# Decoder layer: biased self-attention, skewed relative cross-attention, expert feed-forward

A Trainium2 kernel in raw Bass, and a series of changes to it. Each change is traced through the code, then its result is given.

For each batch row the kernel runs self-attention over `PAIRS` head pairs, then cross-attention over `QUADS` groups of four heads; an expert feed-forward block follows. The sync queue moves data, the tensor queue does the matmuls, and the scalar, vector and gpsimd queues do the exponentials, maxima and masking, all ordered by explicit semaphore counts. The self-attention bias comes from `lines_d`, copied to 128 rows per head in `rows_d` and loaded skewed into `table[i]`. In cross-attention each of the `XT` = 32 tiles per quad has a relative term that goes from PSUM to `relb`, out to `skew_d` and back skewed into `skw`. `rel_copied`, `rel_stored`, `rel_buf_free` and `skew_free` pass the four `relb` and four `skw` buffers round, while `LEAD` and `LAG` set how far each stage runs ahead.

## The inputs

The reference program's inputs, by name, type and shape:

~~~text
x: float32 [4, 1024, 512]
ctx_1024: float32 [4, 1024, 512]
L0_attn_wq: float32 [512, 1024]
L0_attn_wk: float32 [512, 1024]
L0_attn_wv: float32 [512, 1024]
L0_attn_wo: float32 [1024, 512]
L0_attn_rel_emb: float32 [32, 16]
L0_xattn_Wq: float32 [512, 512]
L0_xattn_bq: float32 [512]
L0_xattn_Wk: float32 [512, 512]
L0_xattn_bk: float32 [512]
L0_xattn_Wv: float32 [512, 512]
L0_xattn_bv: float32 [512]
L0_xattn_Er: float32 [1024, 32]
L0_ffn_Wg: float32 [512, 16]
L0_ffn_bg: float32 [16]
L0_ffn_w1: float32 [16, 512, 512]
L0_ffn_b1: float32 [16, 1]
L0_ffn_w2: float32 [16, 512, 512]
L0_ffn_b2: float32 [16, 1]
L0_ffn_w3: float32 [16, 512, 512]
L0_ffn_b3: float32 [16, 1]
~~~

## The kernel

This version passes the check below. Parts that the changes do not touch are left out, as marked.

~~~python
from contextlib import ExitStack
import numpy as np
import concourse.bass as bass
from concourse import mybir
F32 = mybir.dt.float32
F32R = mybir.dt.float32r
U32 = mybir.dt.uint32
ALU = mybir.AluOpType
ACT = mybir.ActivationFunctionType
AX = mybir.AxisListType
P = 128
S, D = 1024, 512
DC = D // P
ST = S // P
HALF = 512
HEADS = 16
DKV = 64
PAIRS = HEADS // 2
INNER = HEADS * DKV
IC = INNER // P
BUCKETS = 32
LINE = 2 * S
TOEP = 2 * S - P
DH = 32
QUADS = HEADS * DH // P
HPQ = P // DH
VW = DH + 2
TP = 2 * ST
QG = 2 * P
XT = HPQ * ST
LEAD = 7
XSCALE = float(DH) ** -0.5
E, TOPK = 16, 128
EPS = 1e-5
BIG = 3.0e38
EXTRA = 2
WXN = 3 * DC * P + EXTRA
def decoder_layer(nc, x, xT, cT, wqkv, wo, rel, onehot, wx, bv, erT, wg, bg, w1, b1, w2, b2, w3, b3,
                  row_base, ident_in, out):
    B = x.shape[0]
    ROWS = B * E
    with ExitStack() as ctx:
        def dram(name, shape):
            return nc.dram_tensor(name, shape, F32, kind="Internal").ap()
        lines_d = dram("lines_d", [HEADS, LINE])
        rows_d = dram("rows_d", [HEADS, P, LINE])
        skew_d = dram("skew_d", [XT, P * S])
        x2_d = dram("x2_d", [B * S, D])
        y_d = dram("y_d", [B * S, D])
        logit_d = dram("logit_d", [B, E, S])
        def sem(name):
            return ctx.enter_context(nc.semaphore(name))
        psum = ctx.enter_context(nc.psum_tensor("psum", [P, 8, HALF], F32))
        SLOT = [psum[:, 0:2, :].rearrange("p a n -> p (a n)"), psum[:, 2:4, :].rearrange("p a n -> p (a n)")]
        PT = [psum[:, 4, :], psum[:, 5, :]]
        OB = [psum[:, 6, :], psum[:, 7, :]]
        const_loaded = sem("const_loaded")
        line_made = sem("line_made")
        line_copied = sem("line_copied")
        line_stored = sem("line_stored")
        ones_set = sem("ones_set")
        xt_loaded = sem("xt_loaded")
        xr_loaded = sem("xr_loaded")
        wo_loaded = sem("wo_loaded")
        ct_loaded = sem("ct_loaded")
        w_loaded = sem("w_loaded")
        wx_loaded = sem("wx_loaded")
        table_loaded = [sem("table_a_loaded"), sem("table_b_loaded")]
        xt_free = sem("xt_free")
        w_free = sem("w_free")
        wx_free = sem("wx_free")
        wo_free = sem("wo_free")
        ct_free = sem("ct_free")
# ... lines 74 to 84 left out
        er_ready = sem("er_ready")
        q_split = sem("q_split")
        k_split = sem("k_split")
        q_stacked = [sem(f"q_stacked{i}") for i in range(HPQ)]
        k_stacked = [sem(f"k_stacked{i}") for i in range(HPQ)]
        slot_read = sem("slot_read")
        probs_scaled = sem("probs_scaled")
# ... lines 92 to 116 left out
        def sbp(name, shape, dt=F32):
            return ctx.enter_context(nc.sbuf_tensor(name, shape, dt))
# ... lines 119 to 132 left out
        def sb(name, shape, dt=F32):
            return attn.enter_context(nc.sbuf_tensor(name, shape, dt))
# ... lines 135 to 143 left out
        table = [sb("table_a", [P, TOEP]), sb("table_b", [P, TOEP])]
        stack = sb("stack", [P, 2 * HPQ, S], F32R)
        vt = sb("vt", [P, ST, 2, P], F32R)
        vx = sb("vx", [P, ST, HPQ, VW])
        sc = [sb(f"sc{i}", [P, S]) for i in range(4)]
        nmax = sb("nmax", [P, 4])
        ptx = [sc[3], sb("ptx", [P, S])]
        pts = sb("pts", [P, 4, ST, QG], F32R)
        pt_hi, pt_lo = ([pts[:, 2 * part + i, :, :] for i in range(2)] for part in range(2))
        o_low = sb("o_low", [P, 2, QG])
        psums = sb("psums", [P, 4])
        pinv = sb("pinv", [P, 4])
        big = sb("big", [P, IC, S])
        relb = [big[:, i, :] for i in range(4)]
        skw = [big[:, 4 + i, :] for i in range(4)]
        er_stack = sb("er_stack", [P, S], F32R)
        bv_sb = sb("bv_sb", [P, D])
        rx = sb("rx", [P, 2])
        lg = sc[1][0:E, :]
        er_raw = sc[1]
        q_hi, q_lo = (table[i][:, 0:S].bitcast(F32R) for i in range(2))
        k_hi, k_lo = (pts[:, i, 0:4, :].rearrange("p a n -> p (a n)") for i in range(2))
        HI, LO = (slice(0, DKV), slice(DKV, P)), (slice(DKV, P), slice(0, DKV))
        q_st = [stack[:, h, :] for h in range(2)]
        kh_st = [stack[:, 2 + h, :] for h in range(2)]
        kl_st = [stack[:, 4 + h, :] for h in range(2)]
        rel_sb = sc[0][0:BUCKETS, 0:HEADS]
        onehot_sb = big[0:BUCKETS, 0:2, :].rearrange("p a n -> p (a n)").rearrange("p (c n) -> p c n", c=4)
        line_sb = big[0:HEADS, 2:4, :].rearrange("p a n -> p (a n)").rearrange("p (c n) -> p c n", c=4)
        block = attn.enter_context(nc.Block())
        def width(t):
            return P * (t + 1)
        def wide_before(i):
            return (ST - 4) * (i // ST) + max(0, i % ST - 4)
        OX, REL = OB[0][:, 0:VW], OB[1]
        CONSTS = [(ident[:, :], ident_in), (wg_sb[:, :, :], wg.rearrange("(c p) e -> p c e", p=P)),
                  (bg_sb[:, :], bg.rearrange("(e a) -> e a", a=1)),
                  (bias1[:, :], b1.rearrange("e a -> a e").to_broadcast([P, E])),
                  (bias2[:, :], b2.rearrange("e a -> a e").to_broadcast([P, E])),
                  (bias3[:, :], b3.rearrange("e a -> a e").to_broadcast([P, E])),
                  (base_sb[:, :], row_base), (bv_sb[:, :], bv.rearrange("(a d) -> a d", a=1).to_broadcast([P, D])),
                  (rel_sb, rel), (onehot_sb, onehot.rearrange("b (c n) -> b c n", c=4))] + \
                 [(er_raw[DH * i:DH * i + DH, :], erT) for i in range(HPQ)]
        NCONST = 16 * len(CONSTS)
        @block.sync
        def _(sp):
            with nc.allow_non_contiguous_dma(reason="small constants"):
                for dst, src in CONSTS:
                    sp.dma_start(dst, src).then_inc(const_loaded, 16)
            sp.wait_ge(line_copied, 1)
            sp.dma_start(lines_d, line_sb.rearrange("h c n -> h (c n)")).then_inc(line_stored, 16)
            sp.wait_ge(line_stored, 16)
            for h in range(HEADS):
                sp.dma_start(rows_d[h], lines_d[h:h + 1, :].to_broadcast([P, LINE])).then_inc(line_stored, 16)
            sp.wait_ge(line_stored, 16 * (HEADS + 1))
            for free in (xt_free, w_free, wx_free, *table_free):
                sp.sem_inc(free, 1)
            sp.sem_inc(wo_free, QUADS)
            sp.sem_inc(skew_free, 4)
            with sp.Fori(0, B) as b:
                sp.wait_ge(xt_free, 1)
                sp.sem_inc(xt_free, -1)
                sp.dma_start(xt[:, :, :], xT[bass.ds(b, 1), :, :].rearrange("a p n -> (a p) n")
                             .rearrange("p (c n) -> p c n", c=DC)).then_inc(xt_loaded, 16)
                sp.dma_start(xr[:, :, :], x[bass.ds(b, 1), :, :].rearrange("a (t p) d -> p (a t) d", p=P)
                             ).then_inc(xr_loaded, 16)
                sp.wait_ge(wo_free, QUADS)
                sp.sem_inc(wo_free, -QUADS)
                sp.dma_start(wo_sb, wo.rearrange("(c p) n -> p c n", p=P)).then_inc(wo_loaded, 16)
                with sp.Fori(0, PAIRS) as hp:
                    sp.wait_ge(w_free, 1)
                    sp.sem_inc(w_free, -1)
                    sp.dma_start(w_all[:, 0:3 * DC * P],
                                 wqkv[bass.ds(hp, 1), :, :].rearrange("a p n -> (a p) n")
                                 ).then_inc(w_loaded, 16)
                    for i in range(2):
                        sp.wait_ge(table_free[i], 1)
                        sp.sem_inc(table_free[i], -1)
                        base = rows_d[bass.ds(2 * hp + i, 1), :, :].rearrange("a p n -> a (p n)")
                        skewed = base[:, P - 1:P - 1 + P * (LINE - 1)].rearrange("a (p n) -> (a p) n", n=LINE - 1)
                        sp.dma_start(table[i][:, :], skewed[:, 0:TOEP]).then_inc(table_loaded[i], 16)
                sp.wait_ge(ct_free, 1)
                sp.sem_inc(ct_free, -1)
                sp.dma_start(ct, cT[bass.ds(b, 1), :, :].rearrange("a p n -> (a p) n")
                             .rearrange("p (c n) -> p c n", c=DC)).then_inc(ct_loaded, 16)
                with sp.Fori(0, QUADS) as qd:
                    sp.wait_ge(wx_free, 1)
                    sp.sem_inc(wx_free, -1)
                    sp.dma_start(wx_sb[:, :], wx[bass.ds(qd, 1), :, :].rearrange("a p n -> (a p) n")
                                 ).then_inc(wx_loaded, 16)
                    for split, parts, at, stacked in ((q_split, (q_hi, q_lo, q_hi, q_lo), 0, q_stacked),
                                                      (k_split, (k_hi, k_hi, k_lo, k_lo), HPQ, k_stacked)):
                        sp.wait_ge(split, 1)
                        sp.sem_inc(split, -1)
                        for h in range(HPQ):
                            for r, part in enumerate(parts):
                                sp.dma_start(stack[DH * r:DH * r + DH, at + h, :].bitcast(F32),
                                             part[DH * h:DH * h + DH, :].bitcast(F32)
                                             ).then_inc(stacked[h], 16)
                    LAG = 3
                    for i in range(XT + LAG):
                        if i < XT:
                            w = width(i % ST)
                            sp.wait_ge(rel_copied, i + 1)
                            sp.dma_start(skew_d[i, 0:P * w].rearrange("(p n) -> p n", n=w),
                                         relb[i % 4][:, 0:w]).then_inc(rel_stored[i % 4], 16)
                        j = i - LAG
                        if j >= 0:
                            w = width(j % ST)
                            sp.wait_ge(rel_stored[j % 4], 16 * (j // 4 + 1))
                            sp.sem_inc(rel_buf_free, 1)
                            sp.wait_ge(skew_free, j + 1)
                            skewed = skew_d[j, P - 1:P - 1 + P * (w - 1)].rearrange("(p n) -> p n", n=w - 1)
                            src = bass.AP(tensor=skewed.tensor, offset=skewed.offset, ap=[[w - 1, P], [1, w]])
                            sp.dma_start(skw[j % 4][:, 0:w], src).then_inc(skew_loaded[j % 4], 16)
                    sp.sem_inc(rel_copied, -XT)
                    sp.sem_inc(skew_free, -XT)
                    for i in range(4):
                        sp.sem_inc(rel_stored[i], -16 * (XT // 4))
                sp.wait_ge(x2_ready, 1)
                sp.sem_inc(x2_ready, -1)
                for dst in (x2_d, y_d):
                    sp.dma_start(dst[bass.ds(b * S, S), :].rearrange("(t p) d -> p t d", p=P), xr[:, :, :]
                                 ).then_inc(x2_stored, 16)
                sp.wait_ge(logits_out, 1)
                sp.sem_inc(logits_out, -1)
                sp.dma_start(logit_d[bass.ds(b, 1), :, :].rearrange("a e n -> (a e) n"), lg
                             ).then_inc(x2_stored, 16)
                sp.wait_ge(x2_stored, 48)
                sp.sem_inc(x2_stored, -48)
        @block.gpsimd
        def _(pool):
            pool.memset(vx[:, :, :, DH:VW], 1.0).then_inc(ones_set, 1)
            with pool.Fori(0, B) as b:
                with pool.Fori(0, PAIRS):
                    for k in range(TP):
                        pool.wait_ge(sums_inverted, k + 1)
                        pool.tensor_scalar(sc[k % 4][:, :], sc[k % 4][:, :], pinv[:, k % 4:k % 4 + 1], 1.0,
                                           ALU.mult, ALU.mult).then_inc(probs_scaled, 1)
                    pool.sem_inc(sums_inverted, -TP)
                with pool.Fori(0, QUADS) as qd:
                    for i in range(XT):
                        t = i % ST
                        pool.wait_ge(skew_loaded[i % 4], 16 * (i // 4 + 1))
                        last = skw[i % 4][:, P * t:P * t + P]
                        pool.affine_select(out=last, in_=last, compare_op=ALU.is_ge, fill=-BIG, base=0,
                                           pattern=[[-1, P]], channel_multiplier=1).then_inc(masked, 1)
                    for i in range(4):
                        pool.sem_inc(skew_loaded[i], -16 * (XT // 4))
        @block.scalar
        def _(act):
            def exp_tile(k, buf, n, skewed=False, sums=None):
                act.wait_ge(max_ready, k + 1)
                if skewed:
                    act.sem_inc(skew_free, 1)
                act.activation(sc[buf][:, 0:n], sc[buf][:, 0:n], ACT.Exp, bias=nmax[:, buf:buf + 1],
                               scale=-1.0, accum_out=sums).then_inc(probs_ready, 1)
            def root_of_variance():
                act.wait_ge(var_ready, 1)
                act.sem_inc(var_ready, -1)
                act.activation(root[:, :], veps[:, :], ACT.Sqrt).then_inc(root_ready, 1)
            def even_transposes():
                for t in range(0, ST, 2):
                    act.wait_ge(pt_for_act, t // 2 + 1)
                    act.copy(xt[:, :, P * t:P * t + P], PT[0].rearrange("p (c n) -> p c n", c=DC)
                             ).then_inc(pt_by_act, 1)
                act.sem_inc(pt_for_act, -(ST // 2))
            act.wait_ge(line_made, 1)
            act.copy(line_sb, psum[0:HEADS, 0:4, :]).then_inc(line_copied, 1)
            act.sem_inc(rel_buf_free, 4)
            act.wait_ge(const_loaded, NCONST)
            with act.Fori(0, B):
                with act.Fori(0, PAIRS):
                    act.wait_ge(proj_for_act, 1)
                    for h in range(2):
                        ins = act.copy(q_st[h][HI[h], :], SLOT[0][HI[h], :])
                    ins.then_inc(hi_ready, 1)
                    act.wait_ge(proj_for_act, 2)
                    for h in range(2):
                        for where in (HI[h], LO[h]):
                            ins = act.copy(kh_st[h][where, :], SLOT[1][HI[h], :])
                    ins.then_inc(hi_ready, 1)
                    for n in range(2):
                        act.wait_ge(proj_for_act, 3 + n)
                        for h in range(2):
                            ins = act.copy(vt[:, 4 * n:4 * n + 4, h, HI[h]],
                                           PT[n].rearrange("p (t h d) -> p t h d", t=4, h=2)[:, :, h, :])
                        ins.then_inc(hi_ready, 1)
                    act.sem_inc(proj_for_act, -4)
                    for k in range(TP + 5):
                        if k >= 6 and k % 2 == 0:
                            g = (k - 6) // 2
                            h = g // 4
                            act.wait_ge(o_ready, g + 1)
                            act.copy(o_low[HI[h], g % 2, :], OB[g % 2][LO[h], 0:QG]).then_inc(o_low_copied, 1)
                        if 3 <= k < TP + 3:
                            j = k - 3
                            q = P * (j % 2)
                            for half in range(2):
                                act.wait_ge(pt_for_act, 2 * j + half + 1)
                                act.copy(pt_hi[j // 2 % 2][:, 4 * half:4 * half + 4, q:q + P],
                                         PT[half].rearrange("p (c n) -> p c n", c=4)).then_inc(pt_hi_ready, 1)
                        if k < TP:
                            exp_tile(k, k % 4, S, sums=psums[:, k % 4:k % 4 + 1])
                            if k < 3:
                                act.sem_inc(slot_read, 1)
                            if k % ST == ST - 1:
                                act.sem_inc(table_free[k // ST], 1)
                    act.sem_inc(max_ready, -TP)
                    act.sem_inc(pt_for_act, -2 * TP)
                    act.sem_inc(o_ready, -TP // 2)
                root_of_variance()
                even_transposes()
                with act.Fori(0, QUADS):
                    for n, hi in enumerate((q_hi, k_hi)):
                        act.wait_ge(proj_for_act, n + 1)
                        act.activation(hi, SLOT[n], ACT.Identity, bias=wx_sb[:, WXN - 2 + n:WXN - 1 + n]
                                       ).then_inc(hi_ready, 1)
                    act.sem_inc(proj_for_act, -2)
                    def copy_rel(i, n):
                        m = min(HALF, width(i % ST) - n)
                        if i >= XT or m <= 0:
                            return
                        act.wait_ge(rel_ready, i + wide_before(i) + n // HALF + 1)
                        if n == 0:
                            act.wait_ge(rel_buf_free, i + 1)
                        act.copy(relb[i % 4][:, n:n + m], REL[:, 0:m]).then_inc(evac_by_act, 1)
                    for i in range(LEAD):
                        copy_rel(i, 0)
                        copy_rel(i, HALF)
                    for i in range(XT + 2):
                        copy_rel(i + LEAD, 0)
                        if i < XT:
                            exp_tile(i, i % 3, width(i % ST), skewed=True)
                        copy_rel(i + LEAD, HALF)
                        j = i - 2
                        if j >= 0 and j % ST >= 4:
                            w = width(j % ST)
                            act.wait_ge(pt_for_act, wide_before(j) + 1)
                            act.copy(ptx[j % 2][:, HALF:w], PT[1][:, 0:w - HALF]).then_inc(pt_by_act, 1)
                    act.sem_inc(max_ready, -XT)
                    act.sem_inc(pt_for_act, -wide_before(XT))
                    act.sem_inc(rel_ready, -(XT + wide_before(XT)))
                    act.sem_inc(rel_buf_free, -XT)
                root_of_variance()
                even_transposes()
        @block.vector
        def _(dve):
            def done(ins):
                ins.then_inc(dve_self, 1)
                dve.wait_ge(dve_self, 1)
                dve.sem_inc(dve_self, -1)
            def normalize_rows():
                for t in range(ST):
                    ins = dve.bn_aggr(mv[:, t, :], stats[:, t, :])
                done(ins)
                dve.tensor_scalar(veps[:, :], mv[:, :, 1], EPS, None, ALU.add).then_inc(var_ready, 1)
                dve.wait_ge(root_ready, 1)
                dve.sem_inc(root_ready, -1)
                done(dve.reciprocal(inv[:, :], root[:, :]))
                done(dve.tensor_tensor(inv[:, :], inv[:, :], veps[:, :], ALU.mult))
                done(dve.tensor_tensor(root[:, :], root[:, :], inv[:, :], ALU.add))
                done(dve.tensor_scalar(root[:, :], root[:, :], 0.5, None, ALU.mult))
                done(dve.reciprocal(rstd[:, :], root[:, :]))
                for t in range(ST):
                    dve.tensor_scalar(xr[:, t, :], xr[:, t, :], mv[:, t, 0:1], rstd[:, t:t + 1],
                                      ALU.subtract, ALU.mult).then_inc(norm_ready, 1)
            def odd_transposes():
                for t in range(1, ST, 2):
                    dve.wait_ge(pt_for_dve, t // 2 + 1)
                    dve.tensor_copy(xt[:, :, P * t:P * t + P], PT[1].rearrange("p (c n) -> p c n", c=DC)
                                    ).then_inc(pt_by_dve, 1)
                dve.sem_inc(pt_for_dve, -(ST // 2))
            dve.wait_ge(ones_set, 1)
            dve.wait_ge(const_loaded, NCONST)
            done(dve.tensor_copy(er_stack[:, :], er_raw[:, :]))
            dve.tensor_tensor(er_stack[DKV:P, :], er_raw[DKV:P, :], er_stack[DKV:P, :].bitcast(F32), ALU.subtract
                              ).then_inc(er_ready, 1)
            with dve.Fori(0, B):
                with dve.Fori(0, PAIRS) as hp:
# ... lines 424 to 434 left out
                    for k in range(TP + 5):
# ... lines 436 to 458 left out
                        if 3 <= k < TP + 3:
                            j = k - 3
                            q = P * (j % 2)
                            for half in range(2):
                                dve.wait_ge(pt_hi_ready, 2 * j + half + 1)
                                chunks = slice(4 * half, 4 * half + 4)
                                dve.tensor_tensor(pt_lo[j // 2 % 2][:, chunks, q:q + P],
                                                  PT[half].rearrange("p (c n) -> p c n", c=4),
                                                  pt_hi[j // 2 % 2][:, chunks, q:q + P].bitcast(F32), ALU.subtract
                                                  ).then_inc(pt_by_dve, 1)
                        if k >= 6 and k % 2 == 0:
                            g = (k - 6) // 2
                            h, q = g // 4, QG * (g % 4)
# ... lines 472 to 491 left out
                with dve.Fori(0, QUADS) as qd:
                    for n, (hi, lo) in enumerate(((q_hi, q_lo), (k_hi, k_lo))):
                        dve.wait_ge(hi_ready, n + 1)
                        done(dve.scalar_tensor_tensor(out=lo, in0=SLOT[n], scalar=wx_sb[:, WXN - 2 + n:WXN - 1 + n],
                                                      in1=hi.bitcast(F32), op0=ALU.add, op1=ALU.subtract))
                        dve.sem_inc((q_split, k_split)[n], 1)
                        dve.sem_inc(evac_by_dve, 1)
                    dve.sem_inc(hi_ready, -2)
                    for n in range(2):
                        dve.wait_ge(proj_for_dve, 1 + n)
                        for t in range(4):
                            ins = dve.tensor_tensor(
                                vx[:, 4 * n + t, :, 0:DH],
                                PT[n][:, P * t:P * t + P].rearrange("p (h d) -> p h d", h=HPQ),
                                bv_sb[:, bass.ds(qd * P, P)].rearrange("p (h d) -> p h d", h=HPQ), ALU.add)
                        ins.then_inc(evac_by_dve, 1)
                    dve.sem_inc(proj_for_dve, -2)
                    for i in range(XT + 4):
                        if i < XT:
                            w = width(i % ST)
                            dve.wait_ge(scores_ready, i + 1)
                            dve.wait_ge(masked, i + 1)
# ... lines 514 to 516 left out
                        if i >= 4:
                            j = i - 4
                            h, t = j // ST, j % ST
                            dve.wait_ge(o_ready, j + 1)
                            done(dve.reciprocal(rx[:, j % 2:j % 2 + 1], OX[:, DH:DH + 1]))
                            cols = xr[:, t, bass.ds(qd * P + DH * h, DH)]
                            dve.scalar_tensor_tensor(out=cols, in0=OX[:, 0:DH], scalar=rx[:, j % 2:j % 2 + 1],
                                                     in1=cols, op0=ALU.mult, op1=ALU.add).then_inc(o_free, 1)
                        if 2 <= i < XT + 2:
                            j = i - 2
                            w = min(HALF, width(j % ST))
                            dve.wait_ge(pt_for_dve, j + 1)
                            dve.tensor_copy(ptx[j % 2][:, 0:w], PT[0][:, 0:w]).then_inc(pt_by_dve, 1)
# ... lines 530 to 550 left out
        def _(pe):
# ... lines 552 to 565 left out
            for c in range(4):
                mm = pe.matmul(psum[0:HEADS, c, :], rel_sb, onehot_sb[:, c, :], start=True, stop=True)
            mm.then_inc(line_made, 1)
            pe.wait_ge(ones_set, 1)
            pe.wait_ge(er_ready, 1)
            pe.sem_inc(o_free, 2)
            with pe.Fori(0, B):
                pe.wait_ge(xt_loaded, 16)
                pe.sem_inc(xt_loaded, -16)
                def project_qk(n):
                    if n == 0:
                        pe.wait_ge(w_loaded, 16)
                        pe.sem_inc(w_loaded, -16)
                    for c in range(DC):
                        mm = pe.matmul(psum[:, n, :], w_sb[:, n // 2, c, :],
                                       xt[:, c, HALF * (n % 2):HALF * (n % 2) + HALF], start=(c == 0),
                                       stop=(c == DC - 1))
                    if n % 2 == 1:
                        mm.then_inc(proj_for_act, 1)
                def attend(more):
# ... lines 586 to 592 left out
                    for k in range(TP + 5):
                        if k < TP:
# ... lines 595 to 599 left out
                            for n in range(2):
                                for part in (kh_st[h], kl_st[h]):
                                    mm = pe.matmul(psum[:, 2 * (k % 2) + n, :], q_st[h][:, P * t:P * t + P],
                                                   part[:, HALF * n:HALF * n + HALF], start=part is not kl_st[h],
                                                   stop=part is kl_st[h])
                            mm.then_inc(scores_ready, 1)
                        elif more and k < TP + 4:
                            project_qk(k - TP)
                        if k >= 6 and k % 2 == 0:
                            g = (k - 6) // 2
                            pe.wait_ge(pt_by_dve, 4 * g + 4)
                            pe.wait_ge(o_free, g + 1)
                            for c in range(ST):
                                for part in (pt_hi, pt_lo):
                                    mm = pe.matmul(OB[g % 2][:, 0:QG], vt[:, c, g // 4, :], part[g % 2][:, c, :],
                                                   start=(c == 0 and part is pt_hi),
                                                   stop=(c == ST - 1 and part is pt_lo))
                            mm.then_inc(o_ready, 1)
                        if 3 <= k < TP + 3:
# ... lines 619 to 638 left out
                with pe.Fori(0, PAIRS - 1):
                    attend(True)
                attend(False)
                pe.wait_ge(o_free, 2)
# ... lines 643 to 657 left out
                with pe.Fori(0, QUADS):
                    def project(a, src):
                        for n in range(2):
                            for c in range(DC):
                                mm = pe.matmul(psum[:, 2 * a + n, :], wxw[:, a, c, :],
                                               src[:, c, HALF * n:HALF * n + HALF], start=(c == 0), stop=(c == DC - 1))
                        return mm
                    def relative(i, n):
                        if i >= XT or n >= width(i % ST):
                            return
                        h, t = i // ST, i % ST
                        w, chunk = width(t), i + wide_before(i) + n // HALF
                        if t == 0:
                            pe.wait_ge(q_stacked[h], 64)
                            pe.sem_inc(q_stacked[h], -64)
                        if chunk >= 1:
                            pe.wait_ge(evac_by_act, chunk)
                        if i >= 1 and n == 0:
                            pe.sem_inc(rel_copied, 1)
                        m = min(HALF, w - n)
                        pe.matmul(REL[:, 0:m], stack[:, h, P * t:P * t + P], er_stack[:, S - w + n:S - w + n + m],
                                  start=True, stop=True).then_inc(rel_ready, 1)
                    pe.wait_ge(wx_loaded, 16)
                    pe.sem_inc(wx_loaded, -16)
                    project(0, xt).then_inc(proj_for_act, 1)
                    project(1, ct).then_inc(proj_for_act, 1)
                    for n in range(2):
# ... lines 685 to 689 left out
                        mm.then_inc(proj_for_dve, 1)
                    for i in range(LEAD):
                        relative(i, 0)
                        relative(i, HALF)
                    for i in range(XT + 4):
                        if i + LEAD == XT:
                            pe.wait_ge(evac_by_act, XT + wide_before(XT))
                            pe.sem_inc(evac_by_act, -(XT + wide_before(XT)))
                            pe.sem_inc(rel_copied, 1)
                        if i < XT:
                            h, t = i // ST, i % ST
                            w = width(t)
                            if i == 0:
                                pe.wait_ge(evac_by_dve, 4)
# ... lines 704 to 708 left out
                            if t == 0:
                                pe.wait_ge(k_stacked[h], 64)
                                pe.sem_inc(k_stacked[h], -64)
                            for n in range(0, w, HALF):
                                m = min(HALF, w - n)
                                mm = pe.matmul(SLOT[i % 2][:, n:n + m], stack[:, h, P * t:P * t + P],
                                               stack[:, HPQ + h, n:n + m], start=True, stop=True)
                            mm.then_inc(scores_ready, 1)
                        relative(i + LEAD, 0)
                        if i >= 4:
                            j = i - 4
# ... lines 720 to 728 left out
                            mm.then_inc(o_ready, 1)
                        relative(i + LEAD, HALF)
                        if 2 <= i < XT + 2:
                            j = i - 2
# ... lines 733 to 736 left out
                            for c in range(t + 1):
                                if c == 4 and wide_before(j) >= 1:
                                    pe.wait_ge(pt_by_act, wide_before(j))
                                mm = pe.transpose(PT[c // 4][:, P * (c % 4):P * (c % 4) + P],
# ... lines 741 to 762 left out
        def sf(name, shape, dt=F32):
            return ffn.enter_context(nc.sbuf_tensor(name, shape, dt))
# ... lines 765 to 787 left out
        BANK = [psum[:, i, :] for i in range(8)]
# ... lines 789 to 811 left out
        def store_rows(sp, b):
            sp.wait_ge(fin_ready, b + 1)
            sp.dma_start(out[b].rearrange("(t p) d -> p t d", p=P), fin[b % 2][:, :, :]
                         ).then_inc(fin_stored[b % 2], 16)
        @block2.sync
        def _(sp):
# ... lines 818 to 820 left out
            with sp.Fori(0, E) as e:
                for n, w in enumerate((w1, w2, w3)):
                    sp.wait_ge(we_free[n], 1)
                    sp.sem_inc(we_free[n], -1)
# ... lines 825 to 839 left out
            def gather(e):
                pool.tensor_copy(idx_g[:, :], rows[:, :, bass.ds(e, 1)].rearrange("p b a -> p (b a)")
                                 ).then_inc(idx_copied, 1)
                pool.wait_ge(idx_copied, 1)
                pool.sem_inc(idx_copied, -1)
                for b in range(B):
                    pool.indirect_dma_start(tok[:, b, :], None, x2_d,
                                            bass.IndirectOffsetOnAxis(ap=idx_g[:, b:b + 1], axis=0)
                                            ).then_inc(gathered[b], 16)
# ... lines 849 to 870 left out
        def _(act):
            act.wait_ge(row_max_ready, 1)
            act.activation(pr[:, :], pr[:, :], ACT.Exp, bias=rmax[:, :], accum_out=rsum[:, :]
                           ).then_inc(row_exp_ready, 1)
            for b in range(B):
                act.wait_ge(fin_var, b + 1)
                act.activation(froot[:, b % 2, :], fve[:, b % 2, :], ACT.Sqrt).then_inc(fin_root, 1)
        @block2.vector
        def _(dve):
            def done(ins):
                ins.then_inc(dve_self, 1)
                dve.wait_ge(dve_self, 1)
                dve.sem_inc(dve_self, -1)
# ... lines 884 to 904 left out
            NT = B * P
# ... lines 906 to 947 left out
        def _(pe):
# ... lines 949 to 951 left out
            NT = B * P
# ... lines 953 to 986 left out
_BUCKETS, _FAR = 32, 128
def _bucket_of_distance():
    rel = np.arange(-(S - 1), S + 1)
    n, half = np.abs(rel), _BUCKETS // 2
    exact = half // 2
    far = exact + (np.log(np.maximum(n, 1).astype(np.float32) / np.float32(exact))
                   / np.float32(np.log(_FAR / exact)) * np.float32(half - exact)).astype(np.int32)
    bucket = (rel > 0) * half + np.where(n < exact, n, np.minimum(far, half - 1))
    return (np.arange(_BUCKETS)[:, None] == bucket[None, :]).astype(np.float32)
def kernel(**inputs):
# ... lines 997 to 1000 left out
    def columns(t):
        return t.reshape(nb, S, DC, P).transpose(0, 3, 2, 1).reshape(nb, P, DC * S)
    def chunks(w, groups):
        return w.reshape(DC, P, groups, P).transpose(2, 1, 0, 3)
    wqkv = np.stack([chunks(a[f"attn_w{n}"], PAIRS) for n in "qkv"], 2).reshape(PAIRS, P, 3 * DC * P)
    wx = np.stack([chunks(a[f"xattn_W{n}"].T, QUADS) for n in "qkv"], 2).reshape(QUADS, P, 3 * DC * P)
    bx = np.stack([a[f"xattn_b{n}"].reshape(QUADS, P) for n in "qk"], 2)
    wx = np.concatenate([wx, bx], 2)
    arrays = dict(
# ... lines 1010 to 1016 left out
    for name, v in arrays.items():
        v = np.ascontiguousarray(v)
        feeds[f"{name}_dram"] = v
        aps[name] = nc.dram_tensor(f"{name}_dram", v.shape, mybir.dt.from_np(v.dtype), kind="ExternalInput").ap()
    out = nc.dram_tensor("out_dram", (nb, S, D), F32, kind="ExternalOutput").ap()
# ... lines 1022 to 1025 left out
~~~

## The check

Each version is built for the chip and then run in the instruction-level simulator with its race detector on. The run must end, and the outputs must be finite and agree with the reference within bounds. A version can fail by a data race (a PSUM bank conflict among them), a semaphore race, a deadlock, NaN or inf, wrong values, a read of memory that it has not written, or a refusal by the build. The simulator fills memory that was never written with NaN and refuses most reads of bytes that still belong to an earlier tile.

## Change 1, to the kernel above

~~~diff
--- before.py
+++ after.py
@@ -231,15 +231,19 @@
                     sp.sem_inc(wx_free, -1)
                     sp.dma_start(wx_sb[:, :], wx[bass.ds(qd, 1), :, :].rearrange("a p n -> (a p) n")
                                  ).then_inc(wx_loaded, 16)
-                    for split, parts, at, stacked in ((q_split, (q_hi, q_lo, q_hi, q_lo), 0, q_stacked),
-                                                      (k_split, (k_hi, k_hi, k_lo, k_lo), HPQ, k_stacked)):
-                        sp.wait_ge(split, 1)
-                        sp.sem_inc(split, -1)
-                        for h in range(HPQ):
-                            for r, part in enumerate(parts):
-                                sp.dma_start(stack[DH * r:DH * r + DH, at + h, :].bitcast(F32),
-                                             part[DH * h:DH * h + DH, :].bitcast(F32)
-                                             ).then_inc(stacked[h], 16)
+                    def stack_part(parts, at, h, r, stacked):
+                        sp.dma_start(stack[DH * r:DH * r + DH, at + h, :].bitcast(F32),
+                                     parts[r][DH * h:DH * h + DH, :].bitcast(F32)).then_inc(stacked[h], 16)
+                    k_parts = (k_hi, k_hi, k_lo, k_lo)
+                    sp.wait_ge(q_split, 1)
+                    sp.sem_inc(q_split, -1)
+                    for h in range(HPQ):
+                        for r in range(HPQ):
+                            stack_part((q_hi, q_lo, q_hi, q_lo), 0, h, r, q_stacked)
+                    sp.wait_ge(k_split, 1)
+                    sp.sem_inc(k_split, -1)
+                    for r in range(HPQ):
+                        stack_part(k_parts, HPQ, 0, r, k_stacked)
                     LAG = 3
                     for i in range(XT + LAG):
                         if i < XT:
@@ -247,6 +251,9 @@
                             sp.wait_ge(rel_copied, i + 1)
                             sp.dma_start(skew_d[i, 0:P * w].rearrange("(p n) -> p n", n=w),
                                          relb[i % 4][:, 0:w]).then_inc(rel_stored[i % 4], 16)
+                        h, r = i // ST + 1, i % ST - 3
+                        if h < HPQ and 0 <= r < HPQ:
+                            stack_part(k_parts, HPQ, h, r, k_stacked)
                         j = i - LAG
                         if j >= 0:
                             w = width(j % ST)
@@ -373,8 +380,8 @@
                         copy_rel(i, HALF)
                     for i in range(XT + 2):
                         copy_rel(i + LEAD, 0)
-                        if i < XT:
-                            exp_tile(i, i % 3, width(i % ST), skewed=True)
+                        if 1 <= i < XT + 1:
+                            exp_tile(i - 1, (i - 1) % 3, width((i - 1) % ST), skewed=True)
                         copy_rel(i + LEAD, HALF)
                         j = i - 2
                         if j >= 0 and j % ST >= 4:
~~~

The change stacks only head 0 of `k_parts` before the skew loop, spreads heads 1 to 3 over its iterations, and runs `exp_tile` one iteration later. Two things are to be checked: whether every `k_stacked[h]` reaches 64 without the sync queue first waiting on work behind that head's scores, and whether `skew_free` still rises early enough for the `rel_buf_free` count that `copy_rel(i + LEAD, 0)` awaits.

Head `h` (1 to 3) is stacked where `i // ST + 1 == h` and `i % ST` is 3 to 6, so at steps `8h - 5` to `8h - 2`. Four copies of 16 make the 64 that the tensor queue awaits at its iteration `8h`. Step `8h - 2` needs `rel_copied` at `8h - 1`, raised by `relative(8h - 1, 0)` in tensor iteration `8h - 8`. The last load in front of it, `j = 8h - 6`, needs `skew_free` at `8h - 5`, hence `exp_tile` through tile `8h - 10`. All of this precedes iteration `8h`.

Before `copy_rel(i + 7, 0)`, `exp_tile` has run through tile `i - 2`, so `skew_free` is `4 + (i - 1)`, or 4 at `i` = 0. The copy awaits `rel_buf_free` at `i + 8`: the initial 4 plus releases of tiles 0 to `i + 3`. Release `i + 3` precedes its own `skew_free` wait and follows load `i + 2`, which needs `i + 3`. From `i` = 1 on, supply equals demand. Its store `i + 6` needs `rel_copied` at `i + 7`, which `relative(i + 7, 0)` raises ahead of its matmul. Iteration 32 runs tile 31.

Verdict: it passes the check.

Result: the version passed the check.

## Change 2, to the kernel above

~~~diff
--- before.py
+++ after.py
@@ -310,6 +310,9 @@
                 act.sem_inc(pt_for_act, -(ST // 2))
             act.wait_ge(line_made, 1)
             act.copy(line_sb, psum[0:HEADS, 0:4, :]).then_inc(line_copied, 1)
+            act.wait_ge(line_stored, 16)
+            for h in range(HEADS):
+                act.dma_start(rows_d[h], lines_d[h:h + 1, :].to_broadcast([P, LINE])).then_inc(line_stored, 16)
             act.sem_inc(rel_buf_free, 4)
             act.wait_ge(const_loaded, NCONST)
             with act.Fori(0, B):
~~~

The change has the scalar queue also issue the `HEADS` copies from `lines_d` to `rows_d`, each incrementing `line_stored`, while the sync queue keeps its own. Two things are to be checked: whether the writes of `rows_d` from the two queues are ordered against each other, and whether `line_stored` at `16 * (HEADS + 1)` implies that all writes of `rows_d` have landed before the table loads.

The sync queue issues `sp.dma_start(rows_d[h], ...)` for 16 heads after `sp.wait_ge(line_stored, 16)`. The scalar queue issues 16 copies with the same source and destination after `act.wait_ge(line_stored, 16)`. That count covers only the `lines_d` store, and neither queue waits for a copy of the other before issuing its own. The Trainium skill's DMA page leaves a waited completion semaphore as the only order between two DMAs. Both queues therefore write `rows_d[0]` and every later row unordered, a data race from the scalar queue's first copy.

The wait at `16 * (HEADS + 1)` = 272 was exact for one store and 16 copies. Now 33 DMAs add 16 each, 528 in all, so 272 can consist of the store and eight copies from each queue, with rows 8 to 15 still unwritten. This second fault is met later, because the table loads stand behind that wait while the double writes start at 16. The two writers carry equal bytes, so the double write alone leaves the same values in either order; the short count could let a load read an unwritten row.

Verdict: it fails with a data race.

Result: the version failed with a data race.

~~~text
RaceCondition: Single-core race (core 0)
WRITE(rows_d) without proper synchronization with prior op WRITE(rows_d) that updates line_stored to 32, but this WRITE only waited on line_stored >= 16. Both are SDMA packets (numbered per (queue, engine) ring, over the whole run, in the order their producers registered them): prior is packets on HWDGE queue of SP (qSPDynamicHW) engines 0,1,2,3,4,5,6,7,8,9,10,11,12,13,14,15 (#15 on engine 0); current is packets on HWDGE queue of Activation (qActDynamicHW) engines 0,1,2,3,4,5,6,7,8,9,10,11,12,13,14,15 (#0 on engine 0): different DMA queues, and nothing but a waited semaphore orders packets acr [cut]
[cut]
~~~

## Change 3, on top of change 1

~~~diff
--- before.py
+++ after.py
@@ -192,10 +192,6 @@
                     sp.dma_start(dst, src).then_inc(const_loaded, 16)
             sp.wait_ge(line_copied, 1)
             sp.dma_start(lines_d, line_sb.rearrange("h c n -> h (c n)")).then_inc(line_stored, 16)
-            sp.wait_ge(line_stored, 16)
-            for h in range(HEADS):
-                sp.dma_start(rows_d[h], lines_d[h:h + 1, :].to_broadcast([P, LINE])).then_inc(line_stored, 16)
-            sp.wait_ge(line_stored, 16 * (HEADS + 1))
             for free in (xt_free, w_free, wx_free, *table_free):
                 sp.sem_inc(free, 1)
             sp.sem_inc(wo_free, QUADS)
@@ -216,6 +212,7 @@
                     sp.dma_start(w_all[:, 0:3 * DC * P],
                                  wqkv[bass.ds(hp, 1), :, :].rearrange("a p n -> (a p) n")
                                  ).then_inc(w_loaded, 16)
+                    sp.wait_ge(line_stored, 16 * (HEADS + 1))
                     for i in range(2):
                         sp.wait_ge(table_free[i], 1)
                         sp.sem_inc(table_free[i], -1)
@@ -244,7 +241,7 @@
                     sp.sem_inc(k_split, -1)
                     for r in range(HPQ):
                         stack_part(k_parts, HPQ, 0, r, k_stacked)
-                    LAG = 3
+                    LAG = 2
                     for i in range(XT + LAG):
                         if i < XT:
                             w = width(i % ST)
@@ -317,6 +314,9 @@
                 act.sem_inc(pt_for_act, -(ST // 2))
             act.wait_ge(line_made, 1)
             act.copy(line_sb, psum[0:HEADS, 0:4, :]).then_inc(line_copied, 1)
+            act.wait_ge(line_stored, 16)
+            for h in range(HEADS):
+                act.dma_start(rows_d[h], lines_d[h:h + 1, :].to_broadcast([P, LINE])).then_inc(line_stored, 16)
             act.sem_inc(rel_buf_free, 4)
             act.wait_ge(const_loaded, NCONST)
             with act.Fori(0, B):
~~~

The change moves the `rows_d` copies from the sync queue to the scalar queue, moves the wait for them to just before the table loads, and lowers `LAG` to 2. Two things are to be checked: whether `line_stored` orders the `lines_d` store, the `rows_d` copies and the table loads across both queues, and whether the skew loop's waits can all be met with `LAG` at 2.

The `lines_d` store is issued first and adds 16, and the scalar queue's copies stand behind `act.wait_ge(line_stored, 16)`, so they read a landed `lines_d`. Sixteen copies of 16 then bring the count to 272 = `16 * (HEADS + 1)`, the full total. The Trainium skill's DMA page ties a full count to landed data, so `sp.wait_ge(line_stored, 16 * (HEADS + 1))` passes only after every row is written, whichever queue carried it. The wait lowers nothing, so later trips pass at once. The scalar queue issues its copies before its loop, so it needs no table load to get there.

Load `j` sits at step `j + 2`, after store `j` and before store `j + 4`, the next on `rel_stored[j % 4]`, so that count is exact. `copy_rel(m, 0)` needs the release of tile `m - 4` at step `m - 2`, whose store needs `rel_copied` at `m - 1`; `relative(m, 0)` has already raised it to `m`. With `m = i + 7`, that release follows load `i + 2`, which needs `skew_free` at `i + 3`; `exp_tile` through tile `i - 2` gives at least `4 + (i - 1)`. The last stacking of head `h`, at step `8h - 2`, now follows load `8h - 5`, which needs `skew_free` at `8h - 4` and so `exp_tile` through tile `8h - 9`, ahead of tensor iteration `8h`. Every wait is met.

Verdict: it passes the check.

Result: the version passed the check.

## Change 4, on top of change 3

~~~diff
--- before.py
+++ after.py
@@ -28,7 +28,7 @@
 TP = 2 * ST
 QG = 2 * P
 XT = HPQ * ST
-LEAD = 7
+LEAD = 8
 XSCALE = float(DH) ** -0.5
 E, TOPK = 16, 128
 EPS = 1e-5
~~~

The change raises `LEAD` from 7 to 8, so that the relative-position matmuls and their copies run one tile further ahead of the scores. Two things are to be checked: whether `rel_copied` is still raised for every tile once with the longer lead, and whether `rel_buf_free` can reach the count `copy_rel(i + LEAD, 0)` awaits given the `skew_free` increments already made by `exp_tile`.

`relative` raises `rel_copied` once for each tile from 1: seven times in the lead loop over tiles 0 to 7, then 24 times for tiles 8 to 31. The branch `i + LEAD == XT`, now at `i` = 24, adds the last. That is 32, one per tile, so this count still balances.

`rel_buf_free` starts at 4, and `copy_rel(m, 0)` awaits `m + 1`. In scalar iteration 0 the guard `1 <= i` skips `exp_tile`, and `copy_rel(8, 0)` awaits 9. The sync queue gives that: it releases tiles 0 to 4, since each release precedes its own `skew_free` wait and load 3 needs only the initial 4. It then stands in front of load 4, which needs `skew_free` at 5.

In scalar iteration 1, `copy_rel(9, 0)` awaits 10, so it needs the release of tile 5. That release follows load 4. The fifth `skew_free` count comes from `exp_tile(0)`, which iteration 1 runs after `copy_rel(9, 0)`. The scalar queue waits for the sync queue at 9 of 10, the sync queue waits for the scalar queue at 4 of 5, and neither moves.

Verdict: it deadlocks.

Result: the version deadlocked.

~~~text
DeadlockException: Deadlock detected!
simulate(): machine quiescent with 8 timeline(s) still parked — deadlock:
  Core 0: ACT waits for SP, SP waits for ACT.
  The program has branches, so an instruction said to be still to come may never run.
  Core 0: ACT is stuck at I-818 (TensorCopy, kernel.py:377): rel_buf_free (Sem159) is 9 and must be >= 10. SP I-174 (EventSemaphore, just before kernel.py:262) adds 1 on each pass of its loop, and SP is stuck in that loop at I-204; 31 more instructions would add to it.
  Core 0: SP is stuck at I-204 (DMACopy, kernel.py:262): skew_free (Sem168) is 4 and must be >= 5. ACT I-820 (EventSemaphore, just before kernel.py:303) would add 1, but comes 1 instruction after I-818, where ACT is stuck; 31 more instructions would add to it.
[cut]
~~~

## Change 5, on top of change 3

~~~diff
--- before.py
+++ after.py
@@ -28,7 +28,7 @@
 TP = 2 * ST
 QG = 2 * P
 XT = HPQ * ST
-LEAD = 7
+LEAD = 8
 XSCALE = float(DH) ** -0.5
 E, TOPK = 16, 128
 EPS = 1e-5
@@ -241,7 +241,7 @@
                     sp.sem_inc(k_split, -1)
                     for r in range(HPQ):
                         stack_part(k_parts, HPQ, 0, r, k_stacked)
-                    LAG = 2
+                    LAG = 3
                     for i in range(XT + LAG):
                         if i < XT:
                             w = width(i % ST)
~~~

The change raises `LEAD` from 7 to 8 and `LAG` from 2 to 3. Two things are to be checked: whether the `skew_free` increments made before `copy_rel(i + LEAD, 0)` let the sync queue raise `rel_buf_free` to the count it awaits, and whether `rel_copied` reaches the stores that run `LAG` tiles ahead of the skewed loads.

`skew_free` starts at 4, and with `exp_tile(i - 1)` placed after `copy_rel(i + LEAD, 0)`, no `exp_tile` has run when scalar iteration 1 reaches `copy_rel(9, 0)`. That call awaits `rel_buf_free` at 10: the initial 4 plus the releases of tiles 0 to 5. The sync queue releases tile `j` before its own `skew_free` wait and after load `j - 1`. Loads 0 to 3 pass on the initial 4, so tiles 0 to 4 are released and the count is 9. Load 4 needs `skew_free` at 5, and tile 5 is released only behind it. The fifth count is in `exp_tile(0)`, one call behind the stuck `copy_rel(9, 0)`. Scalar waits for sync and sync waits for scalar: a deadlock.

With `LAG` 3, load 4 sits at step 7, whose store needs `rel_copied` at 8. `relative(8, 0)` raises that in tensor iteration 0, after the copies of tiles 0 to 7, so the stores do reach their count. The longer lag moves the step at which load 4 stands but not the `skew_free` count it needs, so the circle remains closed.

Verdict: it deadlocks.

Result: the version deadlocked.

~~~text
DeadlockException: Deadlock detected!
simulate(): machine quiescent with 8 timeline(s) still parked — deadlock:
  Core 0: ACT waits for SP, SP waits for ACT.
  The program has branches, so an instruction said to be still to come may never run.
  Core 0: ACT is stuck at I-818 (TensorCopy, kernel.py:377): rel_buf_free (Sem159) is 9 and must be >= 10. SP I-177 (EventSemaphore, just before kernel.py:262) adds 1 on each pass of its loop, and SP is stuck in that loop at I-206; 31 more instructions would add to it.
  Core 0: SP is stuck at I-206 (DMACopy, kernel.py:262): skew_free (Sem168) is 4 and must be >= 5. ACT I-820 (EventSemaphore, just before kernel.py:303) would add 1, but comes 1 instruction after I-818, where ACT is stuck; 31 more instructions would add to it.
[cut]
~~~

## Change 6, on top of change 3

~~~diff
--- before.py
+++ after.py
@@ -241,7 +241,7 @@
                     sp.sem_inc(k_split, -1)
                     for r in range(HPQ):
                         stack_part(k_parts, HPQ, 0, r, k_stacked)
-                    LAG = 2
+                    LAG = 3
                     for i in range(XT + LAG):
                         if i < XT:
                             w = width(i % ST)
~~~

The change raises `LAG` from 2 to 3, so that each skewed load into `skw` is issued three tiles behind the matching store to `skew_d`. Two things are to be checked: whether the four `relb` buffers are released through `rel_buf_free` in time for `copy_rel` at `LEAD` 7, and whether each `rel_stored[j % 4]` wait still covers the store whose `skew_d` row is read.

`copy_rel(m, 0)` rewrites `relb[m % 4]` and awaits `rel_buf_free` at `m + 1`, hence the release of tile `m - 4`. With `LAG` 3 that release is at step `m - 1`, behind the store of tile `m - 1`, which needs `rel_copied` at `m`. `relative(m, 0)` raises it to `m` after the copies through tile `m - 1` and ahead of the matmul that this copy awaits. With `m = i + 7`, the release also follows load `i + 2`, which needs `skew_free` at `i + 3`. `exp_tile` has run through tile `i - 2`, giving `4 + (i - 1)` for `i` from 1 and 4 at `i` = 0. The buffers are released in time.

Store `j` adds 16 to `rel_stored[j % 4]`. The load's wait for `16 * (j // 4 + 1)` is at step `j + 3`, while the next store on that semaphore, `j + 4`, is issued at step `j + 4`. The awaited value is thus the sum of all stores issued on it, and it is reached only when store `j` has landed. Steps 32 to 34 drain loads 29 to 31, and the reset of 128 equals eight stores per semaphore.

Verdict: it passes the check.

Result: the version passed the check.

## Change 7, on top of change 3

~~~diff
--- before.py
+++ after.py
@@ -212,7 +212,6 @@
                     sp.dma_start(w_all[:, 0:3 * DC * P],
                                  wqkv[bass.ds(hp, 1), :, :].rearrange("a p n -> (a p) n")
                                  ).then_inc(w_loaded, 16)
-                    sp.wait_ge(line_stored, 16 * (HEADS + 1))
                     for i in range(2):
                         sp.wait_ge(table_free[i], 1)
                         sp.sem_inc(table_free[i], -1)
@@ -241,7 +240,7 @@
                     sp.sem_inc(k_split, -1)
                     for r in range(HPQ):
                         stack_part(k_parts, HPQ, 0, r, k_stacked)
-                    LAG = 2
+                    LAG = 3
                     for i in range(XT + LAG):
                         if i < XT:
                             w = width(i % ST)
~~~

The change removes the sync queue's wait on `line_stored` in front of the table loads and raises `LAG` from 2 to 3. Two things are to be checked: whether the skew loop's `rel_copied`, `rel_buf_free` and `skew_free` waits can all be met with `LAG` at 3, and whether the scalar queue's writes of `rows_d` are ordered before the loads into `table[i]`.

With `LAG` 3, the release of tile `m - 4` that `copy_rel(m, 0)` awaits is at step `m - 1`, whose store needs `rel_copied` at `m`. `relative(m, 0)` raises that before the matmul the copy awaits. For `m = i + 7` the release follows load `i + 2`, which needs `skew_free` at `i + 3`, and `exp_tile` through tile `i - 2` provides at least `4 + (i - 1)`. The skew loop's waits can be met.

The scalar queue writes `rows_d[h]` with 16 DMAs, each adding 16 to `line_stored`. The sync queue loads `table[i]` from `rows_d` behind `sp.wait_ge(table_free[i], 1)`, and on the first pair it has raised `table_free`, `w_free`, `xt_free` and `wo_free` itself. The deleted line was its wait on `line_stored`, so the first load, of `rows_d[0]` into `table[0]`, is issued with no count of the copies awaited.

The Trainium skill's DMA page orders a DMA that reads what another wrote only by a wait on the first one's semaphore. The copy and the load are on different queues, so the read of `rows_d` races with the write, and a chip could load a row before it is there.

Verdict: it fails with a data race.

Result: the version failed with a data race.

~~~text
RaceCondition: Single-core race (core 0)
READ(rows_d) without proper synchronization with prior op WRITE(rows_d) that updates line_stored to 32, but this READ only waited on line_stored >= 0. Both are SDMA packets (numbered per (queue, engine) ring, over the whole run, in the order their producers registered them): prior is packets on HWDGE queue of Activation (qActDynamicHW) engines 0,1,2,3,4,5,6,7,8,9,10,11,12,13,14,15 (#0 on engine 0); current is packets on HWDGE queue of SP (qSPDynamicHW) engines 0,1,2,3,4,5,6,7,8,9,10,11,12,13,14,15 (#19 on engine 0): different DMA queues, and nothing but a waited semaphore orders packets across [cut]
[cut]
~~~

## Change 8, to the kernel above

~~~diff
--- before.py
+++ after.py
@@ -192,10 +192,6 @@
                     sp.dma_start(dst, src).then_inc(const_loaded, 16)
             sp.wait_ge(line_copied, 1)
             sp.dma_start(lines_d, line_sb.rearrange("h c n -> h (c n)")).then_inc(line_stored, 16)
-            sp.wait_ge(line_stored, 16)
-            for h in range(HEADS):
-                sp.dma_start(rows_d[h], lines_d[h:h + 1, :].to_broadcast([P, LINE])).then_inc(line_stored, 16)
-            sp.wait_ge(line_stored, 16 * (HEADS + 1))
             for free in (xt_free, w_free, wx_free, *table_free):
                 sp.sem_inc(free, 1)
             sp.sem_inc(wo_free, QUADS)
~~~

The change deletes the sync queue's copies from `lines_d` to `rows_d` together with the waits on `line_stored` around them. Two things are to be checked: whether the read of `line_sb` by the `lines_d` store is ordered before `big` is written again, and whether every byte of `rows_d` that the loads into `table[i]` read has been written.

`line_sb` is `big[0:HEADS, 2:4, :]`, the first 16 partitions of `relb[2]` and `relb[3]`. In the printed lines only the scalar queue's `copy_rel` writes these again, in the cross-attention quads. The diff deletes both of the sync queue's waits on `line_stored`, and the scalar block has none, so the store's own semaphore is no longer awaited by either. That rewrite, however, comes only after all `PAIRS` trips of self-attention, so the second place is reached first.

`rows_d` is an internal DRAM tensor, and the deleted loop `sp.dma_start(rows_d[h], ...)` filled all 16 of its `[P, LINE]` blocks. The table loads stay. On the first pair the sync queue passes `sp.wait_ge(table_free[i], 1)` on the count it raised itself.

It then reads `rows_d[0]` from element 127 as 128 rows of `TOEP` = 1920 elements, each row starting `LINE - 1` = 2047 after the one before. Nothing of that source has been filled, and the simulator holds NaN in memory never written. The load into `table[0]` therefore takes in NaN throughout, where the relative bias should be.

Verdict: it produces NaN or inf.

Result: the version produced NaN or inf.

~~~text
NonfiniteError: rows_d has 245760 nan elements, 100%
~~~
